# A change to a kernel

A Trainium2 kernel in Tile for eight cores. Each change is traced through the code before it is run; then its result is given, and at the end why.

## The kernel

This version passes the check below.

~~~python
from contextlib import ExitStack
from concourse import bass, mybir
F32 = mybir.dt.float32
BF16 = mybir.dt.bfloat16
I32 = mybir.dt.int32
ACT = mybir.ActivationFunctionType
ALU = mybir.AluOpType
ENG = mybir.EngineType
B = 4
N = 100
D = 320
DP = 384
H = 20
JP = 366
CTX = 192
EPS = 1e-5
JT = (121, 120, 120)
U_SELF = (
    ((0, ((0, 0), (1, 0))), (1, ((0, 0), (1, 0)))),
    ((2, ((0, 0), (1, 0))), (3, ((0, 0), (1, 0)))),
    ((0, ((2, 0),)), (1, ((2, 0),))),
)
_BL = [(m, t) for m in range(3) for t in range(3)]
U_CROSS = tuple(
    ((ga, tuple(bl[i:i + 2])), (ga + 1, tuple(bl[i:i + 2])))
    for ga, bl in ((0, _BL), (2, _BL[:6])) for i in range(0, len(bl), 2)
)
def input_shard_spec():
    b8 = ("core_a", "core_b", "hbm")
    return {"x": (b8, None, None), "ctx_768": (b8, None, None)}
def kernel(tc, ins, outs):
    nc = tc.nc
    out = outs[0]
    P = "L0_xattn_"
    with ExitStack() as es:
        const = es.enter_context(tc.sbuf_pool(name="const", bufs=1))
        work = es.enter_context(tc.sbuf_pool(name="work", bufs=3))
        ps_s = es.enter_context(tc.psum_pool(name="ps_s", bufs=2))
        ps_o = es.enter_context(tc.psum_pool(name="ps_o", bufs=2))
        ps_m = es.enter_context(tc.psum_pool(name="ps_m", bufs=2))
        es.enter_context(tc.manual_schedule(engines={ENG.Activation}))
        x0 = const.tile([N, B, D], BF16, name="x0")
        xv = ins["x"][:, :, :].rearrange("b n d -> n b d")
        vec = const.tile([32, DP], BF16, name="vec")
        w = {}
        def load_w(eng, key, n=D):
            t = const.tile([128, 3, max(n, DP)], BF16, name="w_" + key)
            src = ins[P + key]
            eng.dma_start(out=t[:, 0:2, 0:n], in_=src[0:256, :].rearrange("(c p) n -> p c n", p=128))
            eng.dma_start(out=t[0:64, 2, 0:n], in_=src[256:320, :])
            w[key] = t
        nc.gpsimd.memset(vec[:, :], 0.0)
        nc.sync.dma_start(out=x0[:, 0:2, :], in_=xv[:, 0:2, :])
        for i, k in enumerate(("n1_g", "n1_b", "n2_g", "n2_b", "n3_g", "n3_b")):
            (nc.sync if i < 2 else nc.gpsimd).dma_start(out=vec[i:i + 1, 0:D], in_=ins[P + k][None, :])
        ctx = const.tile([128, B, 3, CTX], BF16, name="ctx")
        nc.gpsimd.memset(ctx[96:128, :, :, :], 0.0)
        load_w(nc.scalar, "q1")
        load_w(nc.scalar, "k1")
        load_w(nc.scalar, "v1")
        cv = ins["ctx_768"]
        nc.sync.dma_start(
            out=ctx[0:120, 0:2, :, :].rearrange("p b t c -> p b (t c)"),
            in_=cv[0:2, 0:360, :].rearrange("b (p t) c -> p b (t c)", t=3))
        nc.sync.dma_start(out=ctx[120:121, :, 0, :], in_=cv[:, 360:361, :].rearrange("b o c -> o b c"))
        wk2 = const.tile([96, 2, DP], BF16, name="wk2")
        wv2 = const.tile([96, 2, D], BF16, name="wv2")
        nc.sync.dma_start(out=wk2[:, :, 0:D], in_=ins[P + "k2"][:, :].rearrange("(c p) n -> p c n", p=96))
        nc.sync.dma_start(out=wv2[:], in_=ins[P + "v2"][:, :].rearrange("(c p) n -> p c n", p=96))
        nc.sync.dma_start(out=x0[:, 2:4, :], in_=xv[:, 2:4, :])
        load_w(nc.sync, "o1_w")
        load_w(nc.sync, "q2")
        nc.sync.dma_start(
            out=ctx[0:120, 2:4, :, :].rearrange("p b t c -> p b (t c)"),
            in_=cv[2:4, 0:360, :].rearrange("b (p t) c -> p b (t c)", t=3))
        load_w(nc.sync, "o2_w")
        load_w(nc.sync, "ff_w1", 2560)
        w2 = const.tile([128, 10, D], BF16, name="w2")
        nc.sync.dma_start(out=w2[:], in_=ins[P + "ff_w2"][:, :].rearrange("(c p) n -> p c n", p=128))
        b2 = const.tile([N, D], BF16, name="b2")
        ident = const.tile([128, 128], BF16, name="ident")
        nc.vector.memset(ident[:], 0.0)
        nc.gpsimd.affine_select(out=ident[:], in_=ident[:], compare_op=ALU.not_equal, fill=1.0,
                                base=0, pattern=[[-1, 128]], channel_multiplier=1)
        pidx = const.tile([128, 1], I32, name="pidx")
        nc.gpsimd.iota(pidx[:], pattern=[[0, 1]], base=0, channel_multiplier=1)
        par_i = const.tile([128, 1], I32, name="par_i")
        nc.vector.tensor_scalar(par_i[:], pidx[:], 4, 1, op0=ALU.logical_shift_right, op1=ALU.bitwise_and)
        mask = const.tile([128, 2], F32, name="mask")
        nc.vector.tensor_copy(mask[:, 1:2], par_i[:])
        nc.vector.tensor_scalar(mask[:, 0:1], mask[:, 1:2], -1.0, 1.0, op0=ALU.mult, op1=ALU.add)
        mhalf = const.tile([N, 1], F32, name="mhalf")
        nc.vector.memset(mhalf[:], -0.5)
        wk2p = wk2
        nc.gpsimd.memset(wk2p[:, :, D:DP], 0.0)
        for k in ("q1", "k1", "q2"):
            nc.gpsimd.memset(w[k][:, :, D:DP], 0.0)
        for k in ("q1", "k1", "v1"):
            nc.vector.memset(w[k][64:128, 2, :], 0.0)
        zt = [const.tile([N, DP], BF16, name=f"z{i}") for i in range(4)]
        at = [const.tile([N, DP], BF16, name=f"a{i}") for i in range(4)]
        for t in zt + at:
            nc.gpsimd.memset(t[:, D + 1:DP], 0.0)
            nc.gpsimd.memset(t[:, D:D + 1], 1.0)
        for k, bk in (("o1_w", "o1_b"), ("q2", None), ("o2_w", "o2_b"), ("ff_w1", "ff_b1")):
            nc.gpsimd.memset(w[k][64:128, 2, :], 0.0)
            if bk is not None:
                nc.gpsimd.dma_start(out=w[k][64:65, 2, 0:ins[P + bk].shape[0]], in_=ins[P + bk][None, :])
        nc.gpsimd.dma_start(out=b2[:], in_=ins[P + "ff_b2"][None, :].broadcast_to([N, D]))
        z_n = [0, 0]
        v1 = [const.tile([128, H, 17], BF16, name=f"v1_{b}") for b in range(B)]
        v2 = [const.tile([128, 3, H, 17], BF16, name=f"v2_{b}") for b in range(B)]
        pt = [const.tile([128, 2, 432], BF16, name=f"pt{i}") for i in range(4)]
        for t in pt:
            nc.gpsimd.memset(t[:, :, 200:432], 0.0)
        for b in range(B):
            nc.gpsimd.memset(v1[b][:, :, 16:17], 1.0)
            nc.gpsimd.memset(v2[b][:, :, :, 16:17], 1.0)
        pt_n = [0]
        gb = const.tile([128, 3, 8], F32, name="gb")
        pv = ps_m.tile([128, 3, 8], BF16, tag="m", name="pv")
        for m in range(3):
            nc.tensor.transpose(pv[:, m, 0:6], vec[0:6, m * 128:(m + 1) * 128], ident[0:6, 0:6])
        nc.vector.tensor_copy(gb[:, :, 0:6], pv[:, :, 0:6])
        ctxT = [const.tile([96, 2, JP], BF16, name=f"ctxT{b}") for b in range(B)]
        k2T = [const.tile([128, 3, JP], BF16, name=f"k2T{b}") for b in range(B)]
        every = [const.tile([N, 8, D], BF16, name=f"every{b}") for b in range(B)]
        mine = [const.tile([N, D], BF16, name=f"mine{b}") for b in range(B)]
        def per_b(shape, dt, name):
            return [const.tile(shape, dt, name=f"{name}{b}") for b in range(B)]
        hT = [per_b([128, 3, N], BF16, f"h{i}T") for i in range(3)]
        aT = [per_b([128, 3, N], BF16, f"a{i}T") for i in range(2)]
        k1T = per_b([128, 3, N], BF16, "k1T")
        qp = [per_b([128, 3, 2, N], BF16, f"q{i}p") for i in range(2)]
        x1 = per_b([N, D], F32, "x1_")
        x2 = per_b([N, D], F32, "x2_")
        x3 = per_b([N, D], F32, "x3_")
        ffT = per_b([128, 10, N], BF16, "ffT")
        xin = [x0[:, b, :] for b in range(B)]
        def ctx_prep(b, act_v):
            for c in range(2):
                p = ps_m.tile([128, 512], BF16, tag="m", name="pctx")
                for t in range(3):
                    nc.tensor.transpose(p[0:96, t * 122:(t + 1) * 122],
                                        ctx[0:122, b, t, c * 96:(c + 1) * 96], ident[0:122, 0:122])
                nc.vector.tensor_copy(ctxT[b][:, c, :], p[0:96, 0:JP])
            for m in range(3):
                p = ps_m.tile([128, 512], F32, tag="m", name="pk2")
                for c in range(2):
                    nc.tensor.matmul(p[:, 0:JP], wk2[:, c, m * 128:(m + 1) * 128], ctxT[b][:, c, :],
                                     start=c == 0, stop=c == 1)
                nc.vector.tensor_copy(k2T[b][:, m, :], p[:, 0:JP])
            for t in range(3):
                p = ps_m.tile([128, 512], F32, tag="m", name="pv2")
                for c in range(2):
                    nc.tensor.matmul(p[0:122, 0:D], ctxT[b][:, c, t * 122:(t + 1) * 122], wv2[:, c, :],
                                     start=c == 0, stop=c == 1)
                o, i = v2[b][0:122, t, :, 0:16], p[0:122, 0:D].rearrange("p (h d) -> p h d", h=H)
                if act_v:
                    nc.scalar.copy(o, i)
                else:
                    nc.vector.tensor_copy(o, i)
        def ln_T(x, h, li):
            st = work.tile([N, 6], F32, name="st")
            mv = work.tile([N, 2], F32, name="mv")
            nc.vector.bn_stats(st[:], x)
            nc.vector.bn_aggr(mv[:], st[:])
            ve = work.tile([N, 1], F32, name="ve")
            nc.vector.tensor_scalar(ve[:], mv[:, 1:2], EPS, None, op0=ALU.add)
            rs = work.tile([N, 1], F32, name="rs")
            nc.gpsimd.tensor_tensor(rs[:], ve[:], mhalf[:], op=ALU.pow)
            z = zt[z_n[0] % 4]
            z_n[0] += 1
            nc.vector.tensor_scalar(z[:, 0:D], x, mv[:, 0:1], rs[:], op0=ALU.subtract, op1=ALU.mult)
            p = ps_m.tile([128, 3, N], BF16, tag="m", name="pln")
            for m in range(3):
                nc.tensor.transpose(p[:, m, :], z[:, m * 128:(m + 1) * 128], ident[0:N, 0:N])
            nc.vector.tensor_scalar(h[:, 0, :], p[:, 0, :], gb[:, 0, 2 * li:2 * li + 1],
                                    gb[:, 0, 2 * li + 1:2 * li + 2], op0=ALU.mult, op1=ALU.add)
            nc.vector.tensor_scalar(h[:, 1, :], p[:, 1, :], gb[:, 1, 2 * li:2 * li + 1],
                                    gb[:, 1, 2 * li + 1:2 * li + 2], op0=ALU.mult, op1=ALU.add)
            nc.vector.tensor_scalar(h[:, 2, :], p[:, 2, :], gb[:, 2, 2 * li:2 * li + 1],
                                    gb[:, 2, 2 * li + 1:2 * li + 2], op0=ALU.mult, op1=ALU.add)
        def proj_T(wt, h):
            p = ps_m.tile([128, 3, N], F32, tag="m", name="pq")
            for m in range(3):
                for k in range(3):
                    nc.tensor.matmul(p[:, m, :], wt[:, k, m * 128:(m + 1) * 128], h[:, k, :],
                                     start=k == 0, stop=k == 2)
            return p
        def q_evac(p, q):
            nc.vector.tensor_tensor(
                q[:], p[:].unsqueeze(2).broadcast_to([128, 3, 2, N]),
                mask[:].unsqueeze(1).unsqueeze(3).broadcast_to([128, 3, 2, N]), op=ALU.mult)
        def scores(units, kT, vt, q, po):
            first = True
            nj = 122 if units is U_CROSS else N
            for unit in units:
                s = ps_s.tile([128, 2, 512], F32, tag="s", name="s")
                nb = len(unit[0][1])
                for i in range(nb):
                    for t, (g, blocks) in enumerate(unit):
                        m, j = blocks[i]
                        nc.tensor.matmul(
                            s[0:nj, t, i * 200:(i + 1) * 200], kT[32 * g:32 * g + 32, m, j * 122:j * 122 + nj],
                            q[32 * g:32 * g + 32, m, :, :].rearrange("p a n -> p (a n)"),
                            start=True, stop=True, tile_position=(32 * g, 0))
                pe = pt[pt_n[0] % len(pt)]
                pt_n[0] += 1
                nc.scalar.activation(pe[0:nj, :, 0:200 * nb], s[0:nj, :, 0:200 * nb], ACT.Exp, scale=0.25)
                for t, (g, blocks) in enumerate(unit):
                    for i, (m, j) in enumerate(blocks):
                        jn = JT[j] if units is U_CROSS else N
                        for par in range(2):
                            h = 8 * m + 2 * g + par
                            o = i * 200 + par * 100
                            v = vt[0:jn, j, h, :] if units is U_CROSS else vt[0:jn, h, :]
                            nc.tensor.matmul(po[:, h * 17:h * 17 + 17], pe[0:jn, t, o:o + 128], v,
                                             start=first, stop=True, skip_group_check=True)
                            first = False
        def attn_out(po, wo, aTt, res, xout):
            ov = po[0:N, 0:340].rearrange("p (h e) -> p h e", e=17)
            r = work.tile([N, H], F32, name="r")
            nc.vector.reciprocal(r[:], ov[:, :, 16])
            a = at[z_n[1] % 4]
            z_n[1] += 1
            nc.vector.tensor_tensor(a[:, 0:D].rearrange("p (h e) -> p h e", e=16), ov[:, :, 0:16],
                                    r[:].unsqueeze(2).broadcast_to([N, H, 16]), op=ALU.mult)
            p = ps_m.tile([128, 3, N], BF16, tag="m", name="pat")
            for m in range(3):
                nc.tensor.transpose(p[:, m, :], a[:, m * 128:(m + 1) * 128], ident[0:N, 0:N])
            nc.vector.tensor_copy(aTt[:], p[:])
            q = ps_m.tile([128, 512], F32, tag="m", name="po_")
            for k in range(3):
                nc.tensor.matmul(q[0:N, 0:D], aTt[:, k, :], wo[:, k, 0:D], start=k == 0, stop=k == 2)
            nc.vector.tensor_tensor(xout, q[0:N, 0:D], res, op=ALU.add)
        def S1(b):
            h = hT[0][b]
            ln_T(xin[b], h, 0)
            q_evac(proj_T(w["q1"], h), qp[0][b])
            p = proj_T(w["k1"], h)
            nc.vector.tensor_copy(k1T[b][:], p[:])
            p = ps_m.tile([128, 512], F32, tag="m", name="pv1")
            for k in range(3):
                nc.tensor.matmul(p[0:N, 0:D], h[:, k, :], w["v1"][:, k, 0:D], start=k == 0, stop=k == 2)
            nc.scalar.copy(v1[b][0:N, :, 0:16], p[0:N, 0:D].rearrange("p (h d) -> p h d", h=H))
        def A1(b):
            po = ps_o.tile([128, 512], F32, tag="o", name="o")
            scores(U_SELF, k1T[b], v1[b], qp[0][b], po)
            return po
        def O1(b, po):
            attn_out(po, w["o1_w"], aT[0][b], xin[b], x1[b][:])
            ln_T(x1[b][:], hT[1][b], 1)
            q_evac(proj_T(w["q2"], hT[1][b]), qp[1][b])
        def A2(b):
            po = ps_o.tile([128, 512], F32, tag="o", name="o")
            scores(U_CROSS, k2T[b], v2[b], qp[1][b], po)
            return po
        def O2(b, po):
            attn_out(po, w["o2_w"], aT[1][b], x1[b][:], x2[b][:])
            ln_T(x2[b][:], hT[2][b], 2)
            nc.vector.memset(hT[2][b][64:65, 2, :], 1.0)
            nc.gpsimd.tensor_tensor(x3[b][:], x2[b][:], b2[:], op=ALU.add)
        def F(b):
            for half in range(2):
                p = ps_s.tile([128, 2, 512], F32, tag="s", name="pff")
                for ag in (1, 0):
                    for u in range(5):
                        c0 = ag * 1280 + (5 * half + u) * 128
                        for k in range(3):
                            nc.tensor.matmul(p[:, ag, u * N:(u + 1) * N], w["ff_w1"][:, k, c0:c0 + 128], hT[2][b][:, k, :],
                                             start=k == 0, stop=k == 2)
                ge = work.tile([128, 500], BF16, name="ge")
                nc.scalar.activation(ge[:], p[:, 1, 0:500], ACT.Gelu)
                nc.vector.tensor_tensor(ffT[b][:, 5 * half:5 * half + 5, :].rearrange("p u n -> p (u n)"),
                                        p[:, 0, 0:500], ge[:], op=ALU.mult)
            p = ps_m.tile([128, 512], F32, tag="m", name="py")
            for k in range(10):
                nc.tensor.matmul(p[0:N, 0:D], ffT[b][:, k, :], w2[:, k, :], start=k == 0, stop=k == 9)
            nc.vector.tensor_tensor(mine[b][:], p[0:N, 0:D], x3[b][:], op=ALU.add)
        S1(0)
        S1(1)
        oa0 = A1(0)
        oa1 = A1(1)
        O1(0, oa0)
        ctx_prep(0, True)
        O1(1, oa1)
        S1(2)
        ob0 = A2(0)
        ctx_prep(1, False)
        S1(3)
        oa2 = A1(2)
        O2(0, ob0)
        ob1 = A2(1)
        O1(2, oa2)
        oa3 = A1(3)
        ctx_prep(2, False)
        O2(1, ob1)
        ob2 = A2(2)
        O1(3, oa3)
        ctx_prep(3, False)
        F(0)
        F(1)
        ob3 = A2(3)
        O2(2, ob2)
        O2(3, ob3)
        F(2)
        F(3)
        with tc.collective(replica_groups=[list(range(8))], shared_outs=[e[:] for e in every], sems=B) as cc:
            for b in range(B):
                inc = cc.remote_dma_broadcast_einops(
                    every[b][:], mine[b][:], remote_sem=cc.sems[b], repeat="R p f -> S p R f")
                cc.wait_inc(cc.sems[b], inc, acquire=[every[b][:]])
        for b in range(B):
            eng = nc.sync if b % 2 == 0 else nc.scalar
            eng.dma_start(out=out[:, :, :].rearrange("(r b) n d -> b n r d", b=B)[b], in_=every[b][:])
~~~

## The check

Each version is built for the chip and then run in the instruction-level simulator with its race detector on. The run must end, and the outputs must be finite and agree with the reference within bounds. A version can fail by a data race, a semaphore race, a deadlock, NaN or inf, wrong values, a read of memory that it has not written, or a refusal by the build. The simulator fills memory that was never written with NaN and refuses most reads of bytes that still belong to an earlier tile. Tile gives a tile its slot at its first write; tiles of one tag take their slots in the order in which the code first writes them, while other ready work may be reordered; a deadlock over slots is found when the kernel is built.

## Change 1, to the kernel above

~~~diff
--- before.py
+++ after.py
@@ -39,45 +39,6 @@
         ps_o = es.enter_context(tc.psum_pool(name="ps_o", bufs=2))
         ps_m = es.enter_context(tc.psum_pool(name="ps_m", bufs=2))
         es.enter_context(tc.manual_schedule(engines={ENG.Activation}))
-        x0 = const.tile([N, B, D], BF16, name="x0")
-        xv = ins["x"][:, :, :].rearrange("b n d -> n b d")
-        vec = const.tile([32, DP], BF16, name="vec")
-        w = {}
-        def load_w(eng, key, n=D):
-            t = const.tile([128, 3, max(n, DP)], BF16, name="w_" + key)
-            src = ins[P + key]
-            eng.dma_start(out=t[:, 0:2, 0:n], in_=src[0:256, :].rearrange("(c p) n -> p c n", p=128))
-            eng.dma_start(out=t[0:64, 2, 0:n], in_=src[256:320, :])
-            w[key] = t
-        nc.gpsimd.memset(vec[:, :], 0.0)
-        nc.sync.dma_start(out=x0[:, 0:2, :], in_=xv[:, 0:2, :])
-        for i, k in enumerate(("n1_g", "n1_b", "n2_g", "n2_b", "n3_g", "n3_b")):
-            (nc.sync if i < 2 else nc.gpsimd).dma_start(out=vec[i:i + 1, 0:D], in_=ins[P + k][None, :])
-        ctx = const.tile([128, B, 3, CTX], BF16, name="ctx")
-        nc.gpsimd.memset(ctx[96:128, :, :, :], 0.0)
-        load_w(nc.scalar, "q1")
-        load_w(nc.scalar, "k1")
-        load_w(nc.scalar, "v1")
-        cv = ins["ctx_768"]
-        nc.sync.dma_start(
-            out=ctx[0:120, 0:2, :, :].rearrange("p b t c -> p b (t c)"),
-            in_=cv[0:2, 0:360, :].rearrange("b (p t) c -> p b (t c)", t=3))
-        nc.sync.dma_start(out=ctx[120:121, :, 0, :], in_=cv[:, 360:361, :].rearrange("b o c -> o b c"))
-        wk2 = const.tile([96, 2, DP], BF16, name="wk2")
-        wv2 = const.tile([96, 2, D], BF16, name="wv2")
-        nc.sync.dma_start(out=wk2[:, :, 0:D], in_=ins[P + "k2"][:, :].rearrange("(c p) n -> p c n", p=96))
-        nc.sync.dma_start(out=wv2[:], in_=ins[P + "v2"][:, :].rearrange("(c p) n -> p c n", p=96))
-        nc.sync.dma_start(out=x0[:, 2:4, :], in_=xv[:, 2:4, :])
-        load_w(nc.sync, "o1_w")
-        load_w(nc.sync, "q2")
-        nc.sync.dma_start(
-            out=ctx[0:120, 2:4, :, :].rearrange("p b t c -> p b (t c)"),
-            in_=cv[2:4, 0:360, :].rearrange("b (p t) c -> p b (t c)", t=3))
-        load_w(nc.sync, "o2_w")
-        load_w(nc.sync, "ff_w1", 2560)
-        w2 = const.tile([128, 10, D], BF16, name="w2")
-        nc.sync.dma_start(out=w2[:], in_=ins[P + "ff_w2"][:, :].rearrange("(c p) n -> p c n", p=128))
-        b2 = const.tile([N, D], BF16, name="b2")
         ident = const.tile([128, 128], BF16, name="ident")
         nc.vector.memset(ident[:], 0.0)
         nc.gpsimd.affine_select(out=ident[:], in_=ident[:], compare_op=ALU.not_equal, fill=1.0,
@@ -91,37 +52,72 @@
         nc.vector.tensor_scalar(mask[:, 0:1], mask[:, 1:2], -1.0, 1.0, op0=ALU.mult, op1=ALU.add)
         mhalf = const.tile([N, 1], F32, name="mhalf")
         nc.vector.memset(mhalf[:], -0.5)
-        wk2p = wk2
-        nc.gpsimd.memset(wk2p[:, :, D:DP], 0.0)
-        for k in ("q1", "k1", "q2"):
-            nc.gpsimd.memset(w[k][:, :, D:DP], 0.0)
+        zt = const.tile([N, 4, DP], BF16, name="zt")
+        at = const.tile([N, 4, DP], BF16, name="at")
+        nc.vector.memset(zt[:, :, D:DP], 0.0)
+        nc.vector.memset(zt[:, :, D:D + 1], 1.0)
+        z_n = [0, 0]
+        x0 = const.tile([N, B, D], BF16, name="x0")
+        xv = ins["x"][:, :, :].rearrange("b n d -> n b d")
+        vec = const.tile([6, DP], BF16, name="vec")
+        nc.vector.memset(vec[:, D:DP], 0.0)
+        w = {}
+        def load_w(eng, key, n=D):
+            t = const.tile([128, 3, max(n, DP)], BF16, name="w_" + key)
+            src = ins[P + key]
+            eng.dma_start(out=t[:, 0:2, 0:n], in_=src[0:256, :].rearrange("(c p) n -> p c n", p=128))
+            eng.dma_start(out=t[0:64, 2, 0:n], in_=src[256:320, :])
+            w[key] = t
+        ctx = const.tile([128, B, 3, CTX], BF16, name="ctx")
+        cv = ins["ctx_768"]
+        for b in range(B):
+            (nc.vector if b < 2 else nc.gpsimd).memset(ctx[96:128, b, :, :], 0.0)
+        def load_ctx(b):
+            nc.sync.dma_start(out=ctx[0:120, b, :, :].rearrange("p t c -> p (t c)"),
+                              in_=cv[b, 0:360, :].rearrange("(p t) c -> p (t c)", t=3))
+        nc.sync.dma_start(out=x0[:, 0:1, :], in_=xv[:, 0:1, :])
+        for i, k in enumerate(("n1_g", "n1_b")):
+            nc.gpsimd.dma_start(out=vec[i:i + 1, 0:D], in_=ins[P + k][None, :])
+        load_w(nc.scalar, "q1")
+        nc.sync.dma_start(out=x0[:, 1:2, :], in_=xv[:, 1:2, :])
+        load_ctx(0)
+        nc.sync.dma_start(out=ctx[120:121, :, 0, :], in_=cv[:, 360:361, :].rearrange("b o c -> o b c"))
+        wk2 = const.tile([96, 2, DP], BF16, name="wk2")
+        wv2 = const.tile([96, 2, D], BF16, name="wv2")
+        load_w(nc.scalar, "k1")
+        load_w(nc.scalar, "v1")
+        nc.sync.dma_start(out=wk2[:, :, 0:D], in_=ins[P + "k2"][:, :].rearrange("(c p) n -> p c n", p=96))
+        nc.sync.dma_start(out=wv2[:], in_=ins[P + "v2"][:, :].rearrange("(c p) n -> p c n", p=96))
+        nc.sync.dma_start(out=x0[:, 2:4, :], in_=xv[:, 2:4, :])
+        load_ctx(1)
+        load_w(nc.sync, "o1_w")
+        for i, k in enumerate(("n2_g", "n2_b", "n3_g", "n3_b")):
+            nc.sync.dma_start(out=vec[i + 2:i + 3, 0:D], in_=ins[P + k][None, :])
+        load_w(nc.sync, "q2")
+        load_ctx(2)
+        load_ctx(3)
+        load_w(nc.sync, "o2_w")
+        load_w(nc.sync, "ff_w1", 2560)
+        w2 = const.tile([128, 10, D], BF16, name="w2")
+        nc.sync.dma_start(out=w2[:], in_=ins[P + "ff_w2"][:, :].rearrange("(c p) n -> p c n", p=128))
+        b2 = const.tile([N, D], BF16, name="b2")
         for k in ("q1", "k1", "v1"):
             nc.vector.memset(w[k][64:128, 2, :], 0.0)
-        zt = [const.tile([N, DP], BF16, name=f"z{i}") for i in range(4)]
-        at = [const.tile([N, DP], BF16, name=f"a{i}") for i in range(4)]
-        for t in zt + at:
-            nc.gpsimd.memset(t[:, D + 1:DP], 0.0)
-            nc.gpsimd.memset(t[:, D:D + 1], 1.0)
-        for k, bk in (("o1_w", "o1_b"), ("q2", None), ("o2_w", "o2_b"), ("ff_w1", "ff_b1")):
-            nc.gpsimd.memset(w[k][64:128, 2, :], 0.0)
-            if bk is not None:
-                nc.gpsimd.dma_start(out=w[k][64:65, 2, 0:ins[P + bk].shape[0]], in_=ins[P + bk][None, :])
-        nc.gpsimd.dma_start(out=b2[:], in_=ins[P + "ff_b2"][None, :].broadcast_to([N, D]))
-        z_n = [0, 0]
-        v1 = [const.tile([128, H, 17], BF16, name=f"v1_{b}") for b in range(B)]
-        v2 = [const.tile([128, 3, H, 17], BF16, name=f"v2_{b}") for b in range(B)]
-        pt = [const.tile([128, 2, 432], BF16, name=f"pt{i}") for i in range(4)]
-        for t in pt:
-            nc.gpsimd.memset(t[:, :, 200:432], 0.0)
-        for b in range(B):
-            nc.gpsimd.memset(v1[b][:, :, 16:17], 1.0)
-            nc.gpsimd.memset(v2[b][:, :, :, 16:17], 1.0)
+        for k in ("q1", "k1"):
+            nc.vector.memset(w[k][:, :, D:DP], 0.0)
+        nc.vector.memset(wk2[:, :, D:DP], 0.0)
+        v1 = const.tile([128, B, H, 17], BF16, name="v1")
+        v2 = const.tile([128, B, 3, H, 17], BF16, name="v2")
+        pt = const.tile([128, 4, 2, 432], BF16, name="pt")
         pt_n = [0]
         gb = const.tile([128, 3, 8], F32, name="gb")
-        pv = ps_m.tile([128, 3, 8], BF16, tag="m", name="pv")
-        for m in range(3):
-            nc.tensor.transpose(pv[:, m, 0:6], vec[0:6, m * 128:(m + 1) * 128], ident[0:6, 0:6])
-        nc.vector.tensor_copy(gb[:, :, 0:6], pv[:, :, 0:6])
+        def gb_prep(part):
+            i0, n = (0, 2) if part == 0 else (0, 6)
+            pv = ps_m.tile([128, 3, 8], BF16, tag="m", name="pv")
+            for m in range(3):
+                nc.tensor.transpose(pv[:, m, 0:n], vec[0:n, m * 128:(m + 1) * 128], ident[0:n, 0:n])
+            lo = 0 if part == 0 else 2
+            nc.vector.tensor_copy(gb[:, :, lo:n], pv[:, :, lo:n])
         ctxT = [const.tile([96, 2, JP], BF16, name=f"ctxT{b}") for b in range(B)]
         k2T = [const.tile([128, 3, JP], BF16, name=f"k2T{b}") for b in range(B)]
         every = [const.tile([N, 8, D], BF16, name=f"every{b}") for b in range(B)]
@@ -155,7 +151,7 @@
                 for c in range(2):
                     nc.tensor.matmul(p[0:122, 0:D], ctxT[b][:, c, t * 122:(t + 1) * 122], wv2[:, c, :],
                                      start=c == 0, stop=c == 1)
-                o, i = v2[b][0:122, t, :, 0:16], p[0:122, 0:D].rearrange("p (h d) -> p h d", h=H)
+                o, i = v2[0:122, b, t, :, 0:16], p[0:122, 0:D].rearrange("p (h d) -> p h d", h=H)
                 if act_v:
                     nc.scalar.copy(o, i)
                 else:
@@ -169,7 +165,7 @@
             nc.vector.tensor_scalar(ve[:], mv[:, 1:2], EPS, None, op0=ALU.add)
             rs = work.tile([N, 1], F32, name="rs")
             nc.gpsimd.tensor_tensor(rs[:], ve[:], mhalf[:], op=ALU.pow)
-            z = zt[z_n[0] % 4]
+            z = zt[:, z_n[0] % 4, :]
             z_n[0] += 1
             nc.vector.tensor_scalar(z[:, 0:D], x, mv[:, 0:1], rs[:], op0=ALU.subtract, op1=ALU.mult)
             p = ps_m.tile([128, 3, N], BF16, tag="m", name="pln")
@@ -205,7 +201,7 @@
                             s[0:nj, t, i * 200:(i + 1) * 200], kT[32 * g:32 * g + 32, m, j * 122:j * 122 + nj],
                             q[32 * g:32 * g + 32, m, :, :].rearrange("p a n -> p (a n)"),
                             start=True, stop=True, tile_position=(32 * g, 0))
-                pe = pt[pt_n[0] % len(pt)]
+                pe = pt[:, pt_n[0] % 4]
                 pt_n[0] += 1
                 nc.scalar.activation(pe[0:nj, :, 0:200 * nb], s[0:nj, :, 0:200 * nb], ACT.Exp, scale=0.25)
                 for t, (g, blocks) in enumerate(unit):
@@ -222,7 +218,7 @@
             ov = po[0:N, 0:340].rearrange("p (h e) -> p h e", e=17)
             r = work.tile([N, H], F32, name="r")
             nc.vector.reciprocal(r[:], ov[:, :, 16])
-            a = at[z_n[1] % 4]
+            a = at[:, z_n[1] % 4, :]
             z_n[1] += 1
             nc.vector.tensor_tensor(a[:, 0:D].rearrange("p (h e) -> p h e", e=16), ov[:, :, 0:16],
                                     r[:].unsqueeze(2).broadcast_to([N, H, 16]), op=ALU.mult)
@@ -243,10 +239,10 @@
             p = ps_m.tile([128, 512], F32, tag="m", name="pv1")
             for k in range(3):
                 nc.tensor.matmul(p[0:N, 0:D], h[:, k, :], w["v1"][:, k, 0:D], start=k == 0, stop=k == 2)
-            nc.scalar.copy(v1[b][0:N, :, 0:16], p[0:N, 0:D].rearrange("p (h d) -> p h d", h=H))
+            nc.scalar.copy(v1[0:N, b, :, 0:16], p[0:N, 0:D].rearrange("p (h d) -> p h d", h=H))
         def A1(b):
             po = ps_o.tile([128, 512], F32, tag="o", name="o")
-            scores(U_SELF, k1T[b], v1[b], qp[0][b], po)
+            scores(U_SELF, k1T[b], v1[:, b], qp[0][b], po)
             return po
         def O1(b, po):
             attn_out(po, w["o1_w"], aT[0][b], xin[b], x1[b][:])
@@ -254,7 +250,7 @@
             q_evac(proj_T(w["q2"], hT[1][b]), qp[1][b])
         def A2(b):
             po = ps_o.tile([128, 512], F32, tag="o", name="o")
-            scores(U_CROSS, k2T[b], v2[b], qp[1][b], po)
+            scores(U_CROSS, k2T[b], v2[:, b], qp[1][b], po)
             return po
         def O2(b, po):
             attn_out(po, w["o2_w"], aT[1][b], x1[b][:], x2[b][:])
@@ -278,12 +274,32 @@
             for k in range(10):
                 nc.tensor.matmul(p[0:N, 0:D], ffT[b][:, k, :], w2[:, k, :], start=k == 0, stop=k == 9)
             nc.vector.tensor_tensor(mine[b][:], p[0:N, 0:D], x3[b][:], op=ALU.add)
+        def late_consts():
+            nc.gpsimd.memset(w["q2"][:, :, D:DP], 0.0)
+            nc.gpsimd.memset(at[:, :, D:DP], 0.0)
+            nc.gpsimd.memset(at[:, :, D:D + 1], 1.0)
+            for k, bk in (("o1_w", "o1_b"), ("q2", None), ("o2_w", "o2_b"), ("ff_w1", "ff_b1")):
+                nc.gpsimd.memset(w[k][64:128, 2, :], 0.0)
+                if bk is not None:
+                    nc.gpsimd.dma_start(out=w[k][64:65, 2, 0:ins[P + bk].shape[0]], in_=ins[P + bk][None, :])
+            nc.gpsimd.dma_start(out=b2[:], in_=ins[P + "ff_b2"][None, :].broadcast_to([N, D]))
+            for b in range(B):
+                nc.gpsimd.memset(hT[2][b][64:128, 2, :], 0.0)
+        def mid_consts():
+            nc.gpsimd.memset(pt[:, :, :, 200:228], 0.0)
+            nc.gpsimd.memset(pt[:, :, :, 400:428], 0.0)
+            nc.gpsimd.memset(v1[:, :, :, 16:17], 1.0)
+            nc.gpsimd.memset(v2[:, :, :, :, 16:17], 1.0)
+        gb_prep(0)
+        mid_consts()
         S1(0)
         S1(1)
+        ctx_prep(0, True)
+        gb_prep(1)
+        late_consts()
         oa0 = A1(0)
         oa1 = A1(1)
         O1(0, oa0)
-        ctx_prep(0, True)
         O1(1, oa1)
         S1(2)
         ob0 = A2(0)
~~~

### Trace

1. The diff, hunk by hunk:
   - The load block moves below the constants `ident`, `mask` and `mhalf`.
   - `zt` and `at` become single tiles `[N, 4, DP]`. `zt`'s padding memsets go to Vector.
   - `vec` shrinks to 6 rows, with only `D:DP` memset.
   - `ctx` gets one memset and one DMA per batch.
   - `x0` loads in three DMAs instead of two.
   - `v1`, `v2` and `pt` become single tiles indexed by batch or slot.
   - `gb` is filled by `gb_prep(0)` and `gb_prep(1)`, each taking a tag "m" PSUM tile.
   - `ctx_prep`, `ln_T`, `scores`, `attn_out`, `S1`, `A1` and `A2` get new indices only.
   - `late_consts` and `mid_consts` hold the deferred memsets and bias DMAs.
   - `ctx_prep(0, True)` moves ahead of `A1(0)`.
   - No semaphore, collective or output line changes.

2. `vec` and `gb`. Is any cell read before a write? `vec[:, D:DP]` is zeroed for all six rows. Rows 0 and 1 come by the gpsimd DMA, and rows 2 to 5 from `vec[i + 2:i + 3, 0:D]` with i = 0..3, in the order n2_g, n2_b, n3_g, n3_b. These are columns 2li and 2li+1 for li = 1, 2. `gb_prep(0)` has n = 2 and reads only `vec[0:2, ...]`, so it takes `pv[:, :, 0:2]`. `gb_prep(1)` has n = 6 and writes columns 2:6 from `pv[:, :, 2:6]`, all of them transposed in that call. Every DMA precedes both calls in the code, and `ln_T` with li = 1 first appears in `O1(0)`, after `gb_prep(1)`.

3. The transposes of `gb_prep` have 2-byte outputs. The Trainium skill's PSUM page says such a transpose writes whole 4-byte words and is safe for even runs that start on 4-byte boundaries. `pv[:, m, 0:n]` starts at 16m bytes with 2 or 6 elements, so each pair fills one aligned word.

4. `pt`. The old memset covered 200:432, the new ones only 200:228 and 400:428. Which columns does `pe[0:jn, t, o:o + 128]` read?
   - With nb = 2, o is 0, 100, 200, 300, so the last read is 300:428. Exp writes 0:400 and the memset gives 400:428.
   - With nb = 1, o is 0 or 100, so the last read is 100:228. Exp writes 0:200, and 200:228 is zero or an old exponential from the same slot.
   - Those extra columns become output rows 100:128 of `po`, while `attn_out` reads `po[0:N, ...]` only.

   In rows, Exp writes 0:100 for self and 0:122 for cross, and the reads stop at 100 or 121. Columns 228:400 are never read with nb = 1. No unwritten byte is reached.

5. Slot reuse of `pt`: `pt_n[0] % 4` gives the same four slots as `len(pt)` gave. A slot's Exp follows the `po` matmuls of four units earlier, a write after a read on overlapping bytes of one tile, which Tile orders. Joining the four slots in one tile can only add orderings from earlier to later code.

6. `v1` and `v2`. The ones column is written by `v1[:, :, :, 16:17]` and `v2[:, :, :, :, 16:17]` in `mid_consts`, before any `S1`. `v1[:, b]` has shape [128, 20, 17], so `vt[0:jn, h, :]` fits; `v2[:, b]` has [128, 3, 20, 17], so `vt[0:jn, j, h, :]` fits. Rows read are at most 100 and 121, and the copies write 0:100 and 0:122. Is the memset of `v2` legal? Its free dims are 4, 3, 20 and 1, with element steps 1020, 340, 17 and 1. That is four element dims, within the 4-D layout, and the first three merge into one run of 240 with step 17.

7. `zt` and `at`. `zt[:, :, D:DP]` gets 0 and then column D gets 1 on Vector, an overlapping pair of writes in code order. Each use writes `z[:, 0:D]` and transposes 384 columns, all written. For chunk 2, rows 64:128 of `h` use `gb` rows built from the zeros in `vec`, so they are zero. `at`'s padding comes from `late_consts`, which is called before `O1(0)`, the first reader.

8. Weights. For q1 and k1, `D:DP` and rows 64:128 of chunk 2 are zeroed by Vector before `S1`. v1 needs only its rows, since it is read at `0:D`. `wk2[:, :, D:DP]` is zeroed before `ctx_prep(0)` reads column block 256:384. q2's two pads, the row zeros of o1_w, o2_w and ff_w1, and the bias rows at partition 64 are all in `late_consts`, each bias DMA after its memset. The first reader of these is `O1(0)`. `b2` is first read in `O2(0)`. No moved write falls behind its reader.

9. `hT[2][b][64:128, 2, :]` is now zeroed on GpSimd. Could that wipe out real data? `ln_T` in `O2` later writes all of `h[:, 2, :]` and then row 64 is set to 1.0. The memset comes earlier in the code on the same bytes, so Tile orders it before both.

10. `ctx`. The memset of rows 96:128 for each b precedes the DMA of rows 0:120 and the DMA of row 120, t = 0. Row 120 at t = 1, 2 and row 121 stay zero. `ctx[0:122, b, t, ...]` is therefore written for every b. Context row 3p + t lands at partition p, as before, so `JT` = (121, 120, 120) still holds.

11. Deadlock. Activation runs in code order, so after its weight DMAs (q1, k1, v1) its sequence is now the v1 copies of batches 0 and 1, then three v2 copies, then the Exps of `A1(0)`. Does a v2 copy wait on something later? It needs a "pv2" tile, fed by `ctxT[0]` and `wv2`, both earlier in the code. Tag "m" has two slots: `pv` of `gb_prep(0)`, the tiles of both `S1`, the eight of `ctx_prep(0)`, then `pv` of `gb_prep(1)`. Each is evacuated before the next but one is written, so each wait points back. Tag "o": oa0 and oa1 fill both slots, `O1(0)` and `O1(1)` read them, and ob0 comes after; this order is unchanged. PSUM use is 4 + 2 + 2 = 8 banks as before.

12. New operands for engines: GpSimd touches only SBUF in the added lines, the added Vector memsets are in SBUF, and casting DMAs are not introduced. Tile sizes hardly change, so no space sum is needed. `load_ctx` merges contiguous `(t c)` on both sides: 120 rows of 576.

13. Weighing: no fault was found. The riskiest access is the read of `pt` up to column 428 after the narrowed memset, closed by `nc.gpsimd.memset(pt[:, :, :, 400:428], 0.0)` and its partner at 200:228. A smaller risk is the builder's view of the five-dimensional `v2` memset. The forecast is a pass.

Verdict before the run: it passes the check (chance of passing: 89 in 100).

### Result

The version passed the check.

## Why change 1 passed

A near version read memory that it had not written, or went out of bounds:

~~~text
concourse.bass_interp.WorkerFailure: Worker process crashed during simulation: 1 (exit code 1), 2 (exit code 1), 3 (exit code 1), 4 (exit code 1), 5 (exit code 1), 6 (exit code 1), 7 (exit code 1), 8 (exit code 1)
Worker 1 raised RuntimeError: Attempt to read data for sbuf tensor gb_192 (id: 30) accessed memory that's uninitialized
(The other workers' errors are in this exception's `raised`, and on stderr.)
~~~

From that version to this one:

~~~diff
--- before.py
+++ after.py
@@ -46,4 +46,9 @@
         pidx = const.tile([128, 1], I32, name="pidx")
         nc.gpsimd.iota(pidx[:], pattern=[[0, 1]], base=0, channel_multiplier=1)
+        par_i = const.tile([128, 1], I32, name="par_i")
+        nc.vector.tensor_scalar(par_i[:], pidx[:], 4, 1, op0=ALU.logical_shift_right, op1=ALU.bitwise_and)
+        mask = const.tile([128, 2], F32, name="mask")
+        nc.vector.tensor_copy(mask[:, 1:2], par_i[:])
+        nc.vector.tensor_scalar(mask[:, 0:1], mask[:, 1:2], -1.0, 1.0, op0=ALU.mult, op1=ALU.add)
         mhalf = const.tile([N, 1], F32, name="mhalf")
         nc.vector.memset(mhalf[:], -0.5)
@@ -66,4 +71,6 @@
         ctx = const.tile([128, B, 3, CTX], BF16, name="ctx")
         cv = ins["ctx_768"]
+        for b in range(B):
+            (nc.vector if b < 2 else nc.gpsimd).memset(ctx[96:128, b, :, :], 0.0)
         def load_ctx(b):
             nc.sync.dma_start(out=ctx[0:120, b, :, :].rearrange("p t c -> p (t c)"),
@@ -95,7 +102,4 @@
         nc.sync.dma_start(out=w2[:], in_=ins[P + "ff_w2"][:, :].rearrange("(c p) n -> p c n", p=128))
         b2 = const.tile([N, D], BF16, name="b2")
-        for b in range(B):
-            nc.vector.memset(ctx[96:128, b, 1:3, :], 0.0)
-            nc.vector.memset(ctx[96:128, b, 0, :], 0.0)
         for k in ("q1", "k1", "v1"):
             nc.vector.memset(w[k][64:128, 2, :], 0.0)
@@ -103,9 +107,4 @@
             nc.vector.memset(w[k][:, :, D:DP], 0.0)
         nc.vector.memset(wk2[:, :, D:DP], 0.0)
-        par_i = const.tile([128, 1], I32, name="par_i")
-        nc.vector.tensor_scalar(par_i[:], pidx[:], 4, 1, op0=ALU.logical_shift_right, op1=ALU.bitwise_and)
-        mask = const.tile([128, 2], F32, name="mask")
-        nc.vector.tensor_copy(mask[:, 1:2], par_i[:])
-        nc.vector.tensor_scalar(mask[:, 0:1], mask[:, 1:2], -1.0, 1.0, op0=ALU.mult, op1=ALU.add)
         v1 = const.tile([128, B, H, 17], BF16, name="v1")
         v2 = const.tile([128, B, 3, H, 17], BF16, name="v2")
@@ -292,10 +291,9 @@
             nc.gpsimd.memset(v1[:, :, :, 16:17], 1.0)
             nc.gpsimd.memset(v2[:, :, :, :, 16:17], 1.0)
-        S1(0)
         gb_prep(0)
-        ctx_prep(0, True)
         mid_consts()
         S1(0)
         S1(1)
+        ctx_prep(0, True)
         gb_prep(1)
         late_consts()
~~~

It holds because every byte that is read is written ahead of its first reader in code order, and no padding memset follows a load of the same bytes. The easiest place to break is `gb`, which the kernel before the change filled in one copy beside the constants, and which the change splits into two calls placed by hand among the stages. `ln_T` with li = 0 reads `gb[:, 0, 0:1]` and `gb[:, 0, 1:2]` (then m = 1 and 2) as pointer scalars, and its first use is in `S1(0)`. `gb_prep(0)` stands before `S1(0)` and writes columns 0:2 for all three m. `gb_prep(1)` writes columns 2:6 before `O1(0)`, the first reader of li = 1.

The near version called `S1(0)` and then `gb_prep(0)`, with a second `S1(0)` further down. Its message names `gb_192` as read while uninitialized, which fits the first `S1(0)`: no line had written `gb` by then. The reading instruction is not named; by the code it is likely the first `tensor_scalar` after the `pln` transposes. The rule comes from the code and the message: Tile orders a read after writes that stand earlier in the code, and a writer placed later supplies nothing. In this version the early `S1(0)` is gone and `gb_prep(0)` leads. The same diff also moves the `ctx` memsets ahead of the loads. In the near version they stood after the `load_ctx` calls and would have zeroed loaded context in rows 96 to 120, a fault of values that the message does not report. No run on a chip is shown.

The trace in hindsight. The forecast was right. The outcome was reached mainly by placing each moved writer before its first reader, in steps 2, 7 and 8. Step 2 shows the order only for li = 1 ("after `gb_prep(1)`"). The order for li = 0, which the near version broke, appears only in passing in step 11, where `pv` of `gb_prep(0)` is listed before both `S1`. Step 13 ranked the `pt` read up to column 428 as riskiest instead. The run settles its doubt about the builder's view of the `v2` memset. Step 12's "casting DMAs are not introduced" rested on input dtypes that are not printed.

To carry over. When a one-time constant setup is split into calls placed among the pipeline stages, list for each column range the call that writes it and the first stage that reads it, and check that the writer stands earlier in the code.
